# A change to a kernel

A Trainium2 kernel in raw Bass. Each change is traced through the code before it is run; then its result is given, and at the end why.

## The inputs

From the reference program:

~~~python
kernel_name = 'mk_adaln_d1_jaxref_r8_c0a7a7'
~~~

The reference program's inputs, by name, type and shape:

~~~text
L0_attn_qkv: float32 [4, 512, 256]
L0_attn_in_proj: float32 [768, 256]
L0_attn_in_proj_bias: float32 [768]
L0_attn_out_w: float32 [256, 256]
L0_attn_out_b: float32 [256]
L0_attn_alibi_slopes: float32 [16]
L0_ffn_gate_w: float32 [8, 256]
L0_ffn_w1: float32 [704, 256]
L0_ffn_w3: float32 [704, 256]
L0_ffn_w2: float32 [256, 704]
L0_ffn_a1: float32 [8, 16, 256]
L0_ffn_b1: float32 [8, 704, 16]
L0_ffn_a3: float32 [8, 16, 256]
L0_ffn_b3: float32 [8, 704, 16]
L0_ffn_a2: float32 [8, 16, 704]
L0_ffn_b2: float32 [8, 256, 16]
L0_c: float32 [4, 256]
L0_wmod: float32 [256, 1536]
~~~

## The kernel

This version passes the check below. Parts that the changes do not touch are left out, as marked.

~~~python
from contextlib import ExitStack
import concourse.bass as bass
from concourse import mybir
P = 128
ALU = mybir.AluOpType
ACT = mybir.ActivationFunctionType
BF16 = mybir.dt.bfloat16
F32 = mybir.dt.float32
U32 = mybir.dt.uint32
LN_EPS = 1e-5
GATE_FLOOR = 0.25
PROB_FLOOR = 1e-10
LORA_SCALE = 2.0
MASKED = -3e38
LN_SLOPE = 0.6931471805599453 / 2 ** 23
LN_AT_ZERO = (127 - 0.043) * 0.6931471805599453
def adaln_block(nc, x, wqkvT, bqk, bv, woT, bo, slopes, gateT, w13T, w2T, a13T, b13T, a2T, b2T, cT, wmod,
                consts, pos_rows, out):
    B, S, D = x.shape
    H = slopes.shape[0]
    DH = D // H
    F = w2T.shape[0]
    E = gateT.shape[1]
    KT = D // P
    NB = S // P
    G = 4
    NG = H // G
    NF = F // P
    FT = F - NF * P
    NFT = NF + 1
    NQK = 2 * KT
    SCALE = float(DH) ** -0.5
    assert (B, S, D, H, F, E) == (4, 512, 256, 16, 704, 8) and FT == 64 and b13T.shape[0] == P
    R_SLOPE = 6 * DH
    R_POS = R_SLOPE + 3
    R_NORM = R_SLOPE + 6
    R_ALL = R_SLOPE + 9
    Q_PART = (0, 0, 1, 0, 1, 2)
    K_PART = (0, 1, 0, 2, 1, 0)
    WIDTH1, WIDTH2 = (128, 256, 384, 512), (512, 384, 256, 128)
    START2 = (0, 512, 1024, 896)
    COLS = 1280
    def pair_units(kind, p):
        h = 2 * p
        if kind == "p1":
            return [[(h, 3, 0)], [(h, 2, 0), (h, 0, 384)], [(h + 1, 3, 0)], [(h + 1, 2, 0), (h + 1, 0, 384)], [(h, 1, 0), (h + 1, 1, 256)]]
        return [[(h, 2, 0), (h + 1, 2, 256)], [(h, 0, 0)], [(h, 1, 0), (h, 3, 384)], [(h + 1, 0, 0)], [(h + 1, 1, 0), (h + 1, 3, 384)]]
    PAIRS, LEAD = H // 2, 4
    UNITS = 5
    LSE_AFTER = 5
    units = []
    for p in range(PAIRS + LEAD):
        p2 = [("p2", (p - LEAD) * UNITS + i, u) for i, u in enumerate(pair_units("p2", p - LEAD))] if p >= LEAD else []
        p1 = [("p1", p * UNITS + i, u) for i, u in enumerate(pair_units("p1", p))] if p < PAIRS else []
        if p1 and p2:
            units += [u for both in zip(p2, p1) for u in both]
        else:
            units += p1 + p2
    for g in range(NG):
        end = [(kind, i) for kind, i, _ in units].index(("p1", 2 * UNITS * (g + 1) - 1))
        units.insert(end + 1 + LSE_AFTER, ("lse", g, None))
    place = {(kind, i): n for n, (kind, i, _) in enumerate(units)}
    NS = 2 * NFT
    HS = S // 2
    def attention_steps(engine, alone):
        late = {"act": {"p1": 2.1 if alone else 1.1, "p2": 0.4}, "dve": {"p1": 0.5}}.get(engine, {})
        floor_late, sum_late = (3.6, 5.9) if alone else (2.6, 3.9)
        steps = []
        if alone and engine in ("pe", "act", "dve"):
            steps += [] if engine == "dve" else [(20 + 4 * b + (1.5 if engine == "act" else 0), "gates", b) for b in range(B)]
            steps += [] if engine == "pe" else [(len(units) + (4.9 if engine == "act" else 4.7), "statistics", 0)]
        for n, (kind, i, parts) in enumerate(units):
            if kind == "lse":
                steps.append((n + {"pe": 0, "act": 0.6, "sp": 0.7, "dve": -LSE_AFTER + 1.7 + alone}[engine], kind, (n, i, parts)))
            elif engine in ("pe", "act") or kind == "p1" and engine == "dve":
                steps.append((n + late.get(kind, 0), kind, (n, i, parts)))
        for p in range(PAIRS):
            end1, end2 = place["p1", UNITS * p + 4], place["p2", UNITS * p + 4]
            if engine == "dve":
                steps.append((place["p2", UNITS * p + 2] + floor_late, "floor", 2 * p))
                steps.append((end2 + floor_late, "floor", 2 * p + 1))
            if p % 2:
                g = p // 2
                if engine in ("act", "dve"):
                    steps.append((end1 + (1.3 if engine == "act" else 1.2) + (1.0 if alone else 0), "norm", g))
                if engine == "pe":
                    steps += [(end2 + sum_late + 0.3 * j, "pv", (g, j)) for j in range(NB)]
                else:
                    steps.append((end2 + sum_late + 1.8, "pv", g))
        steps.append((len(units) + sum_late + 1.1, "y", 0))
        return steps
    def ffn_steps(engine, alone):
        steps = []
        own = engine == "pe"
        for n in range(NS):
            if alone:
                base, second, down = 2.0 * n, 2.0 * (n + 1) + 0.1, 2.0 * (n + 2) + 0.6
                pace = 0.08
            else:
                base = FIRST_BASE[n] if n < len(FIRST_BASE) else FIRST_BASE[-1] + STEP * (n - len(FIRST_BASE) + 1)
                second, down = base + 5.1, base + STEP + 3.1
                pace = 1.0
            if own:
                steps += [(base, "base", (n, 0)), (base + pace, "base", (n, 1)), (base + 2 * pace, "first", n), (second, "second", n),
                          (down, "down_t", n), (down + pace, "down_o", n)]
            else:
                steps += [(base + 2 * pace + 0.5, "first", n), (second + 0.5, "second", n)]
            if n % NFT == NFT - 1:
                steps.append((down + (0.5 if alone else 1.3), "weigh", n // NFT))
                steps.append((down + (0.7 if alone else 2.3), "result", n // NFT))
        return steps
    FIRST_BASE, STEP = (-9, -6, 1.1), 8.2
    def merged(engine, attention, ffn):
        return sorted((attention_steps(engine, not ffn) if attention else []) + (ffn_steps(engine, not attention) if ffn else []),
                      key=lambda step: step[0])
    def ring(ffn):
        return (0, 1, 2) if ffn else (0, 1, 2, 4, 5)
    with ExitStack() as ctx:
        def sb(name, shape, dt=F32):
            return ctx.enter_context(nc.sbuf_tensor(name, shape, dt))
        ps = ctx.enter_context(nc.psum_tensor("ps", [P, 8, 512], F32))
        ATT_BANK, FFN_BANK, T_BANK, OUT_BANK = 3, 4, 6, 7
        scratch = nc.dram_tensor("qk_scratch", (NQK * P, 3, S), BF16, kind="Internal").ap()
        const = sb("const", [P, 896])
# ... lines 125 to 137 left out
        gates = sb("gates", [P, B, 2, D])
# ... lines 139 to 149 left out
        QA, KA = sb("QA", [P, H, S], BF16), sb("KA", [P, H, S], BF16)
        V, Vsuf = sb("V", [P, NB, H, 32]), sb("Vsuf", [P, 2, H, 32])
        shift, zsum = sb("shift", [P, H, NB]), sb("zsum", [P, H, NB])
        zbits, logz, zinv = sb("zbits", [P, G * NB]), sb("logz", [P, G * NB]), sb("zinv", [P, G * NB])
        za, ze = sb("za", [P, G * NB]), sb("ze", [P, G * NB])
        lse, lse_r = sb("lse", [P, G * NB]), sb("lse_r", [P, G * NB])
        lse_p, lse_t = sb("lse_p", [P, 3, G * NB], BF16), sb("lse_t", [3 * G * NB, P], BF16)
        NPROB = 6
# ... lines 158 to 171 left out
        pickT = route[:, 0:4 * S].rearrange("p (k n) -> p k n", k=4)
        pickw = route[:, 4 * S:7 * S].rearrange("p (k n) -> p k n", k=3)
        um = route[:, 7 * S:11 * S].rearrange("p (k n) -> p k n", k=4)
        wmod_s = route[:, 0:KT * 6 * D].rearrange("p (k n) -> p k n", k=KT)
        select = route[0:B, 3072:3072 + B * P].rearrange("p (b n) -> p b n", b=B)
        g_abs, g_sgn, g_all = [route[0:B, c:c + 2 * D] for c in (3584, 4096, 4608)]
        sil, gw, tm = sb("sil", [P, 2, HS]), sb("gw", [P, 2, HS]), sb("tm", [P, 2, HS])
        act1, act2, gsum = sb("act1", [P, 2, HS]), sb("act2", [P, 2, HS]), sb("gsum", [P, 2, HS])
        per = dict(
            gbias_ready=1, x_biased=NB,
            ln1_now=2, ln1_xhat=NB, h1T_ps=KT, h1T_ready=KT,
            ln2_stat=NB, ln2_aggr=NB, ln2_veps=1, ln2_bits=1, ln2_log=1, ln2_seed=1, ln2_poly=8, ln2_xhat=NB, h2T_ps=KT, h2T_ready=KT,
            mod1_now=1, mod2_now=1, qk_ps=NQK, qk_evac=NQK, qk_hi=NQK, qk_res=NQK, qk_mid=NQK, qk_parts=NQK, v_ps=NB, v_ready=2 * NB,
            vsuf_mid=1, vsuf_ready=1, parts_a_out=32, parts_b_out=32, rows_a_landed=16 * 12, rows_b_landed=16 * 12,
            p1_ps=UNITS * PAIRS, p1_max=UNITS * PAIRS, p1_done=UNITS * PAIRS, zbits_ready=NG, log_ready=NG, lse_first=NG, zinv_ready=NG,
            log_poly=6 * NG, lse_ready=NG, lse_hi=NG, lse_res=NG, lse_mid=NG, lse_parts=NG,
            lse_ps=NG, lse_evac=NG, lse_landed=48 * NG, p2_ps=UNITS * PAIRS, p2_exp=UNITS * PAIRS, p2_ready=H, pv_ps=NG, att_ready=NG // 2,
            y_ps=NB, y_gated=NB, x1_ready=NB,
            logit_ps=1, logit_ready=1, top_ready=NB, topi_ready=NB, topf_ready=1, rdiff_ready=1, rexp_ready=1,
            rsum_ready=1, rw_ready=1, pick_ready=3, pick_ps=3, pickT_ready=4, pickd_ready=1, pickw_ready=2, u_ps=2, um_ready=4,
            fa_ps=NS, fa_tanh=NS, fa_gate=NS, fa_act=NS, fb_ps=NS, fb_tanh=NS, fb_gate=NS, fb_act=NS, gw_ready=2 * NS, gsum_ready=NS,
            down_ps=NS, tm_1=2, tm_2=2, tm_ready=2, o_ps=NB, o_gated=NB, o_ready=NB, store_done=16 * NB)
        for first in ("ln1a", "ln1b"):
            blocks = NB if first == "ln1a" else (B - 1) * NB
            per.update({f"{first}_stat": blocks, f"{first}_aggr": blocks, f"{first}_veps": 1, f"{first}_bits": 1, f"{first}_log": 1,
                        f"{first}_seed": 1, f"{first}_poly": 8})
        once = """const_in x_in x_rest_in c_in wmod_in wmod_rest_in wqkv_in small_in rows_in out_w_in zero_done ffn_in cs_ready select_ready
            mod_ps mod_evac modt_ready gate_ps gate_abs gate_sgn gate_neg gate_floor gate_rows gate_wide gates_ready sl_1 sl_2 sl_3 sl_4 sl_5
            slope_wide bq_scaled const_ready""".split()
        s = {n: ctx.enter_context(nc.semaphore(n)) for n in [*per, *once]}
        block = ctx.enter_context(nc.Block())
        QK_ORDER = (0, 2, 1, 3)
        def wait(eng, name, b, k):
            eng.wait_ge(s[name], b * per[name] + k)
        def wait_apart(eng, name, b, k):
            if isinstance(b, int):
                return wait(eng, name, b, k)
            value = eng.to_reg(b * per[name] + k)
            eng.wait_ge(s["const_ready"], 2)
            eng.wait_ge(s[name], value)
        def tile_cols(f):
            return (f * 2 * P, P) if f < NF else (NF * 2 * P, FT)
        def of_step(n):
            f, half = n % NFT, n // NFT
            return f, slice(half * HS, (half + 1) * HS), FFN_BANK + n % 2, n % 2, P if f < NF else FT
        @block.sync
        def _(sp):
            def load(dst, src, name):
                sp.dma_start(dst, src).then_inc(s[name], 16)
            xv = x.rearrange("b (i p) d -> p (b i) d", p=P)
            load(xs[:, 0:NB, :], xv[:, 0:NB, :], "x_in")
            load(c_t[:], cT.rearrange("(k p) b -> p k b", p=P), "c_in")
            load(const[:], consts, "const_in")
            load(wqkv[:], wqkvT.rearrange("(k p) n -> p k n", p=P), "wqkv_in")
            load(b_qk[:], bqk, "small_in")
            load(b_v[:], bv.rearrange("(o d) -> o d", o=1).to_broadcast([P, D]), "small_in")
            load(b_o[:], bo.rearrange("(o d) -> o d", o=1).to_broadcast([P, D]), "small_in")
            load(slope[:], slopes.rearrange("(h o) -> h o", o=1), "small_in")
            load(gate_w[:], gateT.rearrange("(k p) e -> p k e", p=P), "small_in")
            for i in range(3):
                load(QA[R_POS + i:R_POS + i + 1, :, :], pos_rows[0], "rows_in")
                load(KA[R_SLOPE + i:R_SLOPE + i + 1, :, :], pos_rows[0], "rows_in")
                load(KA[R_NORM + i:R_NORM + i + 1, :, :], pos_rows[1], "rows_in")
            load(xs[:, NB:, :], xv[:, NB:, :], "x_rest_in")
            sp.wait_ge(s["slope_wide"], 6)
            for i in range(3):
                load(QA[R_SLOPE + i:R_SLOPE + i + 1, :, :], slope_w[:, i, :], "rows_in")
                load(KA[R_POS + i:R_POS + i + 1, :, :], slope_w[:, 3 + i, :], "rows_in")
            def regroup(b):
                for half, written, landed in ((0, "parts_a_out", "rows_a_landed"), (1, "parts_b_out", "rows_b_landed")):
                    wait(sp, "qk_parts", b, 2 * half + 2)
                    for side in range(2):
                        t = side * KT + half
                        sp.dma_start(scratch[t * P:(t + 1) * P], qk_p[:, t, :, :]).then_inc(s[written], 16)
                    wait(sp, written, b, 32)
                    heads = slice(half * H // 2, (half + 1) * H // 2)
                    for side, dst, parts in ((0, QA, Q_PART), (1, KA, K_PART)):
                        t = side * KT + half
                        src = scratch[t * P:(t + 1) * P].rearrange("(h d) c q -> d h c q", d=DH)
                        for r, part in enumerate(parts):
                            sp.dma_start(dst[r * DH:(r + 1) * DH, heads, :], src[:, :, part, :]).then_inc(s[landed], 16)
            def run(ba, bf):
                for _, kind, n in merged("sp", ba is not None, bf is not None):
                    if kind == "lse":
                        n = n[1]
                        wait(sp, "lse_evac", ba, n + 1)
                        for i in range(3):
                            sp.dma_start(QA[R_NORM + i:R_NORM + i + 1, n * G:(n + 1) * G, :],
                                         lse_t[i * G * NB:(i + 1) * G * NB, :]).then_inc(s["lse_landed"], 16)
                    elif kind == "result":
                        for i in (2 * n, 2 * n + 1):
                            wait(sp, "o_ready", bf, i + 1)
                            sp.dma_start(out[bf, i * P:(i + 1) * P, :], xs[:, bf * NB + i, :]).then_inc(s["store_done"], 16)
            regroup(0)
            run(0, None)
            with sp.Fori(0, B - 1) as b:
                regroup(b + 1)
                run(b + 1, b)
            run(None, B - 1)
            sp.wait_ge(s["store_done"], B * per["store_done"])
        @block.gpsimd
        def _(pool):
            def load(dst, src, name):
                pool.dma_start(dst, src).then_inc(s[name], 16)
            wmod_v = wmod.rearrange("(k p) n -> p k n", p=P)
            load(wmod_s[:, :, 0:2 * D], wmod_v[:, :, 0:2 * D], "wmod_in")
            nc.gpsimd.memset(V[:], 0.0).then_inc(s["zero_done"], 1)
            nc.gpsimd.memset(w2[:], 0.0).then_inc(s["zero_done"], 1)
            nc.gpsimd.memset(a2[:], 0.0).then_inc(s["zero_done"], 1)
            nc.gpsimd.memset(floor_c[:], PROB_FLOOR).then_inc(s["zero_done"], 1)
            nc.gpsimd.memset(half_c[:], 0.5).then_inc(s["zero_done"], 1)
            pool.wait_ge(s["zero_done"], 3)
            load(wmod_s[:, :, 2 * D:], wmod_v[:, :, 2 * D:], "wmod_rest_in")
            wov = woT.rearrange("(g2 o c d) n -> o c d g2 n", g2=NG // 2, o=2, c=G)
            for odd in range(2):
                for c in range(G):
                    load(wo[32 * c + odd * DH:32 * c + (odd + 1) * DH, :, :], wov[odd, c], "out_w_in")
            load(w13[:], w13T.rearrange("(k p) n -> p k n", p=P), "ffn_in")
            load(b13[:], b13T, "ffn_in")
            load(a13[:], a13T.rearrange("(k p) n -> p k n", p=P), "ffn_in")
            load(w2[:, 0:NF, :], w2T[0:NF * P].rearrange("(f p) n -> p f n", p=P), "ffn_in")
            load(w2[0:FT, NF, :], w2T[NF * P:F], "ffn_in")
            load(a2[:, 0:NF, :], a2T[0:NF * P].rearrange("(f p) n -> p f n", p=P), "ffn_in")
            load(a2[0:FT, NF, :], a2T[NF * P:F], "ffn_in")
            load(b2[:], b2T, "ffn_in")
            def front(b):
                wait(pool, "v_ready", b, 2 * NB)
                nc.gpsimd.tensor_tensor(Vsuf[:, 1], V[:, 2], V[:, 3], ALU.add).then_inc(s["vsuf_mid"], 1)
                wait(pool, "vsuf_mid", b, 1)
                nc.gpsimd.tensor_tensor(Vsuf[:, 0], V[:, 1], Vsuf[:, 1], ALU.add).then_inc(s["vsuf_ready"], 1)
            def bias_of_y(b):
                nc.gpsimd.tensor_tensor(gbias, gates[:, b, 0, :], b_o[:], ALU.mult).then_inc(s["gbias_ready"], 1)
                wait(pool, "gbias_ready", b, 1)
                for i in range(NB):
                    nc.gpsimd.tensor_tensor(xs[:, b * NB + i, :], xs[:, b * NB + i, :], gbias, ALU.add).then_inc(s["x_biased"], 1)
            def routing(b):
                wait(pool, "pickT_ready", b, 2)
                nc.gpsimd.tensor_tensor(pickw[:, 2, :], pickT[:, 1, :], pickT[:, 0, :], ALU.subtract).then_inc(s["pickd_ready"], 1)
                wait(pool, "pickT_ready", b, 4)
                for k in range(2):
                    nc.gpsimd.tensor_tensor(pickw[:, k, :], pickT[:, k, :], pickT[:, 2 + k, :], ALU.mult).then_inc(s["pickw_ready"], 1)
            def ffn(b):
                routing(b)
                for n in range(NS):
                    f, cols, _, turn, m = of_step(n)
                    wait(pool, "fa_act", b, n + 1)
                    if n >= 1:
                        wait(pool, "gsum_ready", b, n)
                    nc.gpsimd.tensor_tensor(gw[0:m, 0, :], act1[0:m, turn, :], pickT[0:m, 2, cols], ALU.mult).then_inc(s["gw_ready"], 1)
                    wait(pool, "fb_act", b, n + 1)
                    nc.gpsimd.tensor_tensor(gw[0:m, 1, :], act2[0:m, turn, :], pickT[0:m, 3, cols], ALU.mult).then_inc(s["gw_ready"], 1)
                    wait(pool, "gw_ready", b, 2 * n + 2)
                    nc.gpsimd.tensor_tensor(gsum[0:m, turn, :], gw[0:m, 0, :], gw[0:m, 1, :], ALU.add).then_inc(s["gsum_ready"], 1)
            front(0)
            pool.wait_ge(s["gates_ready"], B)
            bias_of_y(0)
            with pool.Fori(0, B - 1) as b:
                front(b + 1)
                bias_of_y(b + 1)
                ffn(b)
            ffn(B - 1)
        @block.scalar
        def _(act):
            def seed(tag, b, cols):
                wait(act, f"{tag}_log", b, 1)
                nc.scalar.activation(rstd0[:, 0:cols], logv[:, 0:cols], ACT.Exp, scale=-0.5).then_inc(s[f"{tag}_seed"], 1)
            def modulate(b, n, dst, bank):
                wait(act, f"mod{n}_now", b, 1)
                for k in range(KT):
                    wait(act, f"h{n}T_ps", b, k + 1)
                    nc.scalar.activation(dst[:, k, :], ps[:, bank + k, :], ACT.Identity, scale=modc[:, n - 1, 1, k:k + 1],
                                         bias=modc[:, n - 1, 0, k:k + 1]).then_inc(s[f"h{n}T_ready"], 1)
            def evacuate_qk(b, n, t):
                wait(act, "qk_ps", b, n + 1)
                scale = SCALE if t < KT else 1.0
                nc.scalar.activation(qk_p[:, t, 0, :], ps[:, (n + 2) % 4, :], ACT.Identity, bias=b_qk[:, t:t + 1],
                                     scale=scale).then_inc(s["qk_hi"], 1)
                if n >= 2:
                    wait(act, "qk_res", b, n - 1)
                nc.scalar.activation(qk_f[:, n % 2, :], ps[:, (n + 2) % 4, :], ACT.Identity, bias=b_qk[:, t:t + 1],
                                     scale=scale).then_inc(s["qk_evac"], 1)
            def routing(b):
                wait(act, "rdiff_ready", b, 1)
                nc.scalar.activation(rexp[:], rdiff[:], ACT.Exp).then_inc(s["rexp_ready"], 1)
                for k in range(3):
                    bank = (5, 3, 5)[k]
                    wait(act, "pick_ps", b, k + 1)
                    nc.scalar.copy(pickT[:, k, :], ps[:, bank, :]).then_inc(s["pickT_ready"], 1)
                nc.scalar.activation(pickT[:, 3, :], ps[:, 5, :], ACT.Identity, scale=-1.0, bias=half_c[:]).then_inc(s["pickT_ready"], 1)
            def run(ba, bf):
                banks = ring(bf is not None)
                for _, kind, n in merged("act", ba is not None, bf is not None):
                    if kind == "p1":
                        at, i, parts = n
                        wait(act, "p1_max", ba, i + 1)
                        for h, blk, c in parts:
                            scores = ps[:, banks[at % len(banks)], c:c + WIDTH1[blk]]
                            last = nc.scalar.activation(scores, scores, ACT.Exp, scale=-1.0, bias=shift[:, h, blk:blk + 1],
                                                        accum_out=zsum[:, h, blk:blk + 1])
                        last.then_inc(s["p1_done"], 1)
                    elif kind == "gates":
                        act.wait_ge(s["gate_wide"], n + 1)
                        nc.scalar.copy(gates[:, n].rearrange("p a d -> p (a d)"), ps[:, 6 + n % 2, :]).then_inc(s["gates_ready"], 1)
                    elif kind == "statistics":
                        seed("ln1b", 0, (B - 1) * NB)
                    elif kind == "norm":
                        wait(act, "log_ready", ba, n + 1)
                        nc.scalar.activation(zinv[:], logz[:], ACT.Exp, scale=-1.0).then_inc(s["zinv_ready"], 1)
                    elif kind == "lse":
                        at, n, _ = n
                        wait(act, "lse_ps", ba, n + 1)
                        if n >= 1:
                            wait(act, "lse_landed", ba, 48 * n)
                        nc.scalar.copy(lse_t[:], ps[:, banks[at % len(banks)], :].bitcast(BF16)[0:3 * G * NB, 0:P]).then_inc(s["lse_evac"], 1)
                    elif kind == "p2":
                        at, i, parts = n
                        p, u = i // UNITS, i % UNITS
                        slot = 2 * p % NPROB
                        wait(act, "p2_ps", ba, i + 1)
                        if 2 * p >= NPROB:
                            wait(act, "pv_ps", ba, (2 * p - NPROB) // G + 1)
                        if u:
                            v = u - 1
                            nc.scalar.activation(prob[:, slot + v // 2, (v % 2) * 512:(v % 2 + 1) * 512], ps[:, banks[at % len(banks)], :],
                                                 ACT.Exp).then_inc(s["p2_exp"], 1)
                        else:
                            nc.scalar.activation(prob[:, slot:slot + 2, 1024:1280], ps[:, banks[at % len(banks)], :].rearrange("p (h n) -> p h n", h=2),
                                                 ACT.Exp).then_inc(s["p2_exp"], 1)
                    elif kind == "pv" and n % 2:
                        wait(act, "pv_ps", ba, n + 1)
                        nc.scalar.copy(att[:, n // 2, :], ps[:, ATT_BANK, :]).then_inc(s["att_ready"], 1)
                    elif kind in ("first", "second"):
                        f, cols, bank, turn, m = of_step(n)
                        slot, x_ = (0, "fa") if kind == "first" else (1, "fb")
                        wait(act, x_ + "_ps", bf, n + 1)
                        if n >= 1:
                            wait(act, x_ + "_act", bf, n)
                        nc.scalar.activation(sil[0:m, slot, :], ps[0:m, bank, 0:HS], ACT.Tanh, scale=0.5).then_inc(s[x_ + "_tanh"], 1)
# ... lines 410 to 430 left out
        def _(dve):
# ... lines 432 to 462 left out
            def normalise(b, n, xhat, mv, rstd):
                for i in range(NB):
                    nc.vector.tensor_scalar(xhat[:, i, :], xs[:, b * NB + i, :], mv[:, i, 0:1], rstd[:, i:i + 1],
                                            ALU.subtract, ALU.mult).then_inc(s[f"ln{n}_xhat"], 1)
            def mod_of(b, n):
                nc.vector.tensor_copy(modc[:, n - 1].rearrange("p a k -> p (a k)"),
                                      mod_t[:, 2 * n - 2:2 * n].rearrange("p a k b -> p (a k) b")[:, :, b]).then_inc(s[f"mod{n}_now"], 1)
            def split_qk(b, n, t):
                wait(dve, "qk_evac", b, n + 1)
                wait(dve, "qk_hi", b, n + 1)
                if n:
                    wait(dve, "qk_parts", b, n)
                nc.vector.tensor_tensor(qk_r, qk_f[:, n % 2, :], qk_p[:, t, 0, :], ALU.subtract).then_inc(s["qk_res"], 1)
                wait(dve, "qk_res", b, n + 1)
                nc.vector.tensor_copy(qk_p[:, t, 1, :], qk_r).then_inc(s["qk_mid"], 1)
                wait(dve, "qk_mid", b, n + 1)
                nc.vector.tensor_tensor(qk_p[:, t, 2, :], qk_r, qk_p[:, t, 1, :], ALU.subtract).then_inc(s["qk_parts"], 1)
            def evacuate_v(b):
                for i in range(NB):
                    wait(dve, "v_ps", b, i // 2 * 2 + 2)
                    dst = V[:, i].rearrange("p (g2 o c) d -> p g2 o c d", g2=NG // 2, o=2)
                    src = ps[:, 2 + i // 2, (i % 2) * D:(i % 2 + 1) * D].rearrange("p (g2 o c d) -> p g2 o c d", g2=NG // 2, o=2, c=G)
                    bias = b_v[:].rearrange("p (g2 o c d) -> p g2 o c d", g2=NG // 2, o=2, c=G)
                    for odd in range(2):
                        nc.vector.tensor_tensor(dst[:, :, odd, :, odd * DH:(odd + 1) * DH], src[:, :, odd], bias[:, :, odd],
                                                ALU.add).then_inc(s["v_ready"], 1)
            def routing(b):
                wait(dve, "logit_ps", b, 1)
                nc.vector.tensor_copy(logit[:].rearrange("p i e -> p (i e)"), ps[:, 5, 0:NB * E]).then_inc(s["logit_ready"], 1)
                wait_apart(dve, "logit_ready", b, 1)
                for i in range(NB):
                    nc.vector.max(top[:, i, :], logit[:, i, :]).then_inc(s["top_ready"], 1)
                for i in range(NB):
                    wait_apart(dve, "top_ready", b, i + 1)
                    nc.vector.max_index(top_i[:, i, :], top[:, i, :], logit[:, i, :]).then_inc(s["topi_ready"], 1)
                nc.vector.tensor_tensor(rdiff[:], top[:, :, 1], top[:, :, 0], ALU.subtract).then_inc(s["rdiff_ready"], 1)
                wait(dve, "topi_ready", b, NB)
                nc.vector.tensor_copy(top_f[:], top_i[:, :, 0:2]).then_inc(s["topf_ready"], 1)
                wait(dve, "topf_ready", b, 1)
                for k in range(2):
                    for i in range(NB):
                        last = nc.vector.tensor_scalar(pick[:, k, i, :], ecol, top_f[:, i, k:k + 1], LORA_SCALE, ALU.is_equal, ALU.mult)
                    last.then_inc(s["pick_ready"], 1)
                wait(dve, "rexp_ready", b, 1)
                nc.vector.tensor_scalar(rsum[:], rexp[:], 1.0, 2.0, ALU.add, ALU.mult).then_inc(s["rsum_ready"], 1)
                wait(dve, "rsum_ready", b, 1)
                nc.vector.reciprocal(rw[:], rsum[:]).then_inc(s["rw_ready"], 1)
                wait(dve, "rw_ready", b, 1)
                for i in range(NB):
                    last = nc.vector.tensor_scalar(pick[:, 2, i, :], ecol, 0.0, rw[:, i:i + 1], ALU.mult, ALU.add)
                last.then_inc(s["pick_ready"], 1)
                wait(dve, "u_ps", b, 2)
                wait(dve, "pickT_ready", b, 1)
                for k in range(2):
                    nc.vector.tensor_tensor(um[:, k, :], ps[:, 6 + k, :], pickT[:, 0, :], ALU.mult).then_inc(s["um_ready"], 1)
                wait(dve, "pickd_ready", b, 1)
                for k in range(2):
                    nc.vector.tensor_tensor(um[:, 2 + k, :], ps[:, 6 + k, :], pickw[:, 2, :], ALU.mult).then_inc(s["um_ready"], 1)
            def run(ba, bf):
                banks = ring(bf is not None)
                for _, kind, n in merged("dve", ba is not None, bf is not None):
                    if kind == "p1":
                        at, i, parts = n
                        wait_apart(dve, "p1_ps", ba, i + 1)
                        for h, blk, c in parts:
                            scores = ps[:, banks[at % len(banks)], c:c + WIDTH1[blk]]
                            last = nc.vector.tensor_tensor_reduce(out=scores, in0=scores, in1=qmask[:, S - WIDTH1[blk]:S], scale=-1.0,
                                                                  scalar=3.3e38, op0=ALU.add, op1=ALU.min, accum_out=shift[:, h, blk:blk + 1])
                        last.then_inc(s["p1_max"], 1)
                    elif kind == "norm":
                        z = zsum[:, G * n:G * (n + 1), :].rearrange("p h i -> p (h i)")
                        wait(dve, "p1_done", ba, 2 * UNITS * (n + 1))
                        nc.vector.tensor_copy(zbits[:], z.bitcast(U32)).then_inc(s["zbits_ready"], 1)
                        wait(dve, "zbits_ready", ba, n + 1)
                        nc.vector.tensor_scalar(logz[:], zbits[:], LN_SLOPE, -LN_AT_ZERO, ALU.mult, ALU.add).then_inc(s["log_ready"], 1)
                        wait(dve, "log_ready", ba, n + 1)
                        nc.vector.tensor_tensor(lse[:], shift[:, G * n:G * (n + 1), :].rearrange("p h i -> p (h i)"), logz[:],
                                                ALU.subtract).then_inc(s["lse_first"], 1)
                    elif kind == "lse":
                        n = n[1]
                        z = zsum[:, G * n:G * (n + 1), :].rearrange("p h i -> p (h i)")
                        wait(dve, "zinv_ready", ba, n + 1)
                        nc.vector.tensor_tensor(za[:], z, zinv[:], ALU.mult).then_inc(s["log_poly"], 1)
                        wait(dve, "log_poly", ba, 6 * n + 1)
                        nc.vector.tensor_scalar(ze[:], za[:], 1.0, None, ALU.subtract).then_inc(s["log_poly"], 1)
                        wait(dve, "log_poly", ba, 6 * n + 2)
                        nc.vector.tensor_scalar(za[:], ze[:], -1 / 4, 1 / 3, ALU.mult, ALU.add).then_inc(s["log_poly"], 1)
                        wait(dve, "log_poly", ba, 6 * n + 3)
                        nc.vector.tensor_tensor(za[:], za[:], ze[:], ALU.mult).then_inc(s["log_poly"], 1)
                        wait(dve, "log_poly", ba, 6 * n + 4)
                        nc.vector.scalar_tensor_tensor(out=za[:], in0=za[:], scalar=-1 / 2, in1=ze[:], op0=ALU.add, op1=ALU.mult).then_inc(s["log_poly"], 1)
                        wait(dve, "log_poly", ba, 6 * n + 5)
                        nc.vector.scalar_tensor_tensor(out=za[:], in0=za[:], scalar=1.0, in1=ze[:], op0=ALU.add, op1=ALU.mult).then_inc(s["log_poly"], 1)
                        wait(dve, "log_poly", ba, 6 * n + 6)
                        nc.vector.tensor_tensor(lse[:], lse[:], za[:], ALU.subtract).then_inc(s["lse_ready"], 1)
                        wait(dve, "lse_ready", ba, n + 1)
                        nc.vector.tensor_copy(lse_p[:, 0, :], lse[:]).then_inc(s["lse_hi"], 1)
                        wait(dve, "lse_hi", ba, n + 1)
                        nc.vector.tensor_tensor(lse_r[:], lse[:], lse_p[:, 0, :], ALU.subtract).then_inc(s["lse_res"], 1)
                        wait(dve, "lse_res", ba, n + 1)
                        nc.vector.tensor_copy(lse_p[:, 1, :], lse_r[:]).then_inc(s["lse_mid"], 1)
                        wait(dve, "lse_mid", ba, n + 1)
                        nc.vector.tensor_tensor(lse_p[:, 2, :], lse_r[:], lse_p[:, 1, :], ALU.subtract).then_inc(s["lse_parts"], 1)
                    elif kind == "floor":
                        slot = n % NPROB
                        wait(dve, "p2_exp", ba, UNITS * (n // 2) + 3 + 2 * (n % 2))
                        nc.vector.tensor_scalar(prob[:, slot, :], prob[:, slot, :], PROB_FLOOR, None, ALU.max).then_inc(s["p2_ready"], 1)
                    elif kind == "statistics":
                        dve.wait_ge(s["x_rest_in"], 16)
                        row_stats("ln1b", 0, NB, (B - 1) * NB, mv1[:, NB:], rstd1[:, NB:])
                    elif kind == "y":
                        wait(dve, "x_biased", ba, NB)
                        for t in range(NB // 2):
                            wait(dve, "y_ps", ba, 2 * t + 2)
                            if t:
# ... lines 578 to 581 left out
                            for i in (2 * t, 2 * t + 1):
                                wait(dve, "y_gated", ba, i + 1)
                                nc.vector.tensor_tensor(xs[:, ba * NB + i, :], xs[:, ba * NB + i, :], ysb[:, i % 2, :],
                                                        ALU.add).then_inc(s["x1_ready"], 1)
                    elif kind in ("first", "second"):
                        f, cols, bank, turn, m = of_step(n)
# ... lines 588 to 590 left out
                        nc.vector.scalar_tensor_tensor(out=sil[m0:m0 + m, slot, :], in0=sil[0:m, slot, :], scalar=1.0, in1=ps[0:m, bank, 0:HS],
                                                       op0=ALU.add, op1=ALU.mult).then_inc(s[x_ + "_gate"], 1)
                        wait(dve, x_ + "_gate", bf, n + 1)
                        if n >= 2:
                            wait(dve, "down_ps", bf, n - 1)
                        h3 = ps[:, bank, HS:2 * HS] if f < NF else ps[FT:2 * FT, bank, 0:HS]
                        nc.vector.tensor_tensor(dst[0:m, turn, :], h3, sil[m0:m0 + m, slot, :], ALU.mult).then_inc(s[x_ + "_act"], 1)
                    elif kind == "weigh":
                        cols = slice(n * HS, (n + 1) * HS)
                        wait(dve, "down_ps", bf, NFT * (n + 1))
                        wait(dve, "pickw_ready", bf, 2)
                        if n:
                            wait(dve, "o_ps", bf, 2)
                        nc.vector.tensor_tensor(tm[:, 0, :], ps[:, T_BANK, 0:HS], pickw[:, 0, cols], ALU.mult).then_inc(s["tm_1"], 1)
                        nc.vector.tensor_tensor(tm[:, 1, :], ps[:, T_BANK, HS:2 * HS], pickw[:, 1, cols], ALU.mult).then_inc(s["tm_2"], 1)
                        wait(dve, "tm_2", bf, n + 1)
                        nc.vector.tensor_tensor(tm[:, 0, :], tm[:, 0, :], tm[:, 1, :], ALU.add).then_inc(s["tm_ready"], 1)
                    elif kind == "result":
                        wait(dve, "o_ps", bf, 2 * n + 2)
# ... lines 610 to 614 left out
                        for i in (2 * n, 2 * n + 1):
                            wait(dve, "o_gated", bf, i + 1)
                            nc.vector.tensor_tensor(xs[:, bf * NB + i, :], xs[:, bf * NB + i, :], osb[:, i % 2, :],
                                                    ALU.add).then_inc(s["o_ready"], 1)
            dve.wait_ge(s["x_in"], 16)
            row_stats("ln1a", 0, 0, NB, mv1[:, 0:NB], rstd1[:, 0:NB])
# ... lines 621 to 687 left out
            def transposes(b, n, xhat, bank):
                for k in range(KT):
                    for i in range(NB):
                        wait(pe, f"ln{n}_xhat", b, i + 1)
                        last = nc.tensor.transpose(ps[:, bank + k, i * P:(i + 1) * P], xhat[:, i, k * P:(k + 1) * P], ident)
                    last.then_inc(s[f"h{n}T_ps"], 1)
            def front(b):
                transposes(b, 1, xhat1, 0)
                wait(pe, "h1T_ready", b, KT)
                for n, t in enumerate(QK_ORDER):
                    for k in range(KT):
                        last = mm(ps[:, (n + 2) % 4, :], wqkv[:, k, t * P:(t + 1) * P], hT[:, k, :], start=k == 0, stop=k == KT - 1)
                    last.then_inc(s["qk_ps"], 1)
                wait(pe, "qk_evac", b, 2)
                for i in range(NB):
                    for k in range(KT):
                        last = mm(ps[:, 2 + i // 2, (i % 2) * D:(i % 2 + 1) * D], hT[:, k, i * P:(i + 1) * P],
                                  wqkv[:, k, 2 * D:3 * D], start=k == 0, stop=k == KT - 1)
                    last.then_inc(s["v_ps"], 1)
            def targets(n):
                f, _, bank, _, _ = of_step(n)
                c0, _ = tile_cols(f)
                return [(ps[:, bank, 0:HS], c0), (ps[:, bank, HS:2 * HS], c0 + P)][:2 if f < NF else 1]
# ... lines 711 to 852 left out
            def modulation(a, chunk):
                for t in range(KT):
                    for k in range(KT):
                        last = mm(ps[:, 4, (a * KT + t) * B:(a * KT + t + 1) * B], wmod_s[:, k, chunk * D + t * P:chunk * D + (t + 1) * P],
                                  c_silu[:, k, :], start=k == 0, stop=k == KT - 1)
                return last
# ... lines 859 to 887 left out
_OUT = (4, 512, 256)
def kernel(L0_attn_qkv, L0_attn_in_proj, L0_attn_in_proj_bias, L0_attn_out_w, L0_attn_out_b, L0_attn_alibi_slopes, L0_ffn_gate_w,
# ... lines 890 to 898 left out
    E, R, D = a["a1"].shape
    F = a["w1"].shape[0]
    def pair(u, v):
        cuts = list(range(0, F, 128))
        return np.concatenate([m[:, n:n + 128] for n in cuts for m in (u, v)], axis=1)
    def ranks(w):
        return w.transpose(0, 2, 1).reshape(E * R, w.shape[1])
# ... lines 906 to 920 left out
    for name, v in arrays.items():
        v = np.ascontiguousarray(v)
        feed[f"in_{name}"] = v
        args.append(nc.dram_tensor(f"in_{name}", v.shape, mybir.dt.from_np(v.dtype), kind="ExternalInput").ap())
    args.append(nc.dram_tensor("result", _OUT, F32, kind="ExternalOutput").ap())
# ... lines 926 to 928 left out
~~~

## The check

Each version is built for the chip and then run in the instruction-level simulator with its race detector on. The run must end, and the outputs must be finite and agree with the reference within bounds. A version can fail by a data race, a semaphore race, a deadlock, NaN or inf, wrong values, a read of memory that it has not written, or a refusal by the build. The simulator fills memory that was never written with NaN and refuses most reads of bytes that still belong to an earlier tile.

## Change 1, to the kernel above

~~~diff
--- before.py
+++ after.py
@@ -62,54 +62,55 @@
     place = {(kind, i): n for n, (kind, i, _) in enumerate(units)}
     NS = 2 * NFT
     HS = S // 2
+    ALONE = dict(act_p1=2.1, act_p2=0.4, dve_p1=0.5, floor=3.6, pv=5.9, pv_pace=0.3, act_pv=1.8, log=2.2, y=1.1,
+                 base=0, step=2.0, pace=0.08, slot2=2.1, down=4.6, after_1=0.5, after_2=0.5, weigh=0.5, result=0.7)
+    BESIDE = dict(act_p1=1.1, act_p2=0.4, dve_p1=0.5, floor=2.6, pv=3.9, pv_pace=0.3, act_pv=1.8, log=1.2, y=1.1,
+                  base=1.1, step=8.2, pace=1.0, slot2=5.1, down=11.3, after_1=0.5, after_2=0.5, weigh=1.3, result=2.3)
     def attention_steps(engine, alone):
-        late = {"act": {"p1": 2.1 if alone else 1.1, "p2": 0.4}, "dve": {"p1": 0.5}}.get(engine, {})
-        floor_late, sum_late = (3.6, 5.9) if alone else (2.6, 3.9)
-        steps = []
-        if alone and engine in ("pe", "act", "dve"):
-            steps += [] if engine == "dve" else [(20 + 4 * b + (1.5 if engine == "act" else 0), "gates", b) for b in range(B)]
-            steps += [] if engine == "pe" else [(len(units) + (4.9 if engine == "act" else 4.7), "statistics", 0)]
+        at = ALONE if alone else BESIDE
+        late = {"act": {"p1": at["act_p1"], "p2": at["act_p2"]}, "dve": {"p1": at["dve_p1"]}}.get(engine, {})
+        end = len(units) + at["pv"] + at["y"]
+        steps = [(end, "y", 0)]
+        if alone and engine in ("pe", "act"):
+            steps += [(20 + 4 * b + (1.5 if engine == "act" else 0), "gates", b) for b in range(B)]
+        if alone and engine in ("act", "dve"):
+            steps.append((end - 2.3 + (0.2 if engine == "act" else 0), "statistics", 0))
         for n, (kind, i, parts) in enumerate(units):
-            if kind == "lse":
-                steps.append((n + {"pe": 0, "act": 0.6, "sp": 0.7, "dve": -LSE_AFTER + 1.7 + alone}[engine], kind, (n, i, parts)))
+            if kind == "lse" and engine != "dve":
+                steps.append((n + {"pe": 0, "act": 0.6, "sp": 0.7, "pool": -LSE_AFTER + at["log"] + 0.5}[engine], kind, (n, i, parts)))
             elif engine in ("pe", "act") or kind == "p1" and engine == "dve":
                 steps.append((n + late.get(kind, 0), kind, (n, i, parts)))
         for p in range(PAIRS):
             end1, end2 = place["p1", UNITS * p + 4], place["p2", UNITS * p + 4]
             if engine == "dve":
-                steps.append((place["p2", UNITS * p + 2] + floor_late, "floor", 2 * p))
-                steps.append((end2 + floor_late, "floor", 2 * p + 1))
+                steps.append((place["p2", UNITS * p + 2] + at["floor"], "floor", 2 * p))
+                steps.append((end2 + at["floor"], "floor", 2 * p + 1))
             if p % 2:
                 g = p // 2
-                if engine in ("act", "dve"):
-                    steps.append((end1 + (1.3 if engine == "act" else 1.2) + (1.0 if alone else 0), "norm", g))
+                if engine in ("act", "pool"):
+                    steps.append((end1 + at["log"] + (0.1 if engine == "act" else 0), "norm", g))
                 if engine == "pe":
-                    steps += [(end2 + sum_late + 0.3 * j, "pv", (g, j)) for j in range(NB)]
-                else:
-                    steps.append((end2 + sum_late + 1.8, "pv", g))
-        steps.append((len(units) + sum_late + 1.1, "y", 0))
+                    steps += [(end2 + at["pv"] + at["pv_pace"] * j, "pv", (g, j)) for j in range(NB)]
+                elif engine == "act":
+                    steps.append((end2 + at["pv"] + at["act_pv"], "pv", g))
         return steps
     def ffn_steps(engine, alone):
+        at = ALONE if alone else BESIDE
         steps = []
-        own = engine == "pe"
         for n in range(NS):
-            if alone:
-                base, second, down = 2.0 * n, 2.0 * (n + 1) + 0.1, 2.0 * (n + 2) + 0.6
-                pace = 0.08
-            else:
-                base = FIRST_BASE[n] if n < len(FIRST_BASE) else FIRST_BASE[-1] + STEP * (n - len(FIRST_BASE) + 1)
-                second, down = base + 5.1, base + STEP + 3.1
-                pace = 1.0
-            if own:
+            base = at["base"] + at["step"] * n
+            if not alone:
+                base = (-9, -6)[n] if n < 2 else base - 2 * at["step"]
+            second, down, pace = base + at["slot2"], base + at["down"], at["pace"]
+            if engine == "pe":
                 steps += [(base, "base", (n, 0)), (base + pace, "base", (n, 1)), (base + 2 * pace, "first", n), (second, "second", n),
                           (down, "down_t", n), (down + pace, "down_o", n)]
             else:
-                steps += [(base + 2 * pace + 0.5, "first", n), (second + 0.5, "second", n)]
+                steps += [(base + 2 * pace + at["after_1"], "first", n), (second + at["after_2"], "second", n)]
             if n % NFT == NFT - 1:
-                steps.append((down + (0.5 if alone else 1.3), "weigh", n // NFT))
-                steps.append((down + (0.7 if alone else 2.3), "result", n // NFT))
+                steps.append((down + at["weigh"], "weigh", n // NFT))
+                steps.append((down + at["result"], "result", n // NFT))
         return steps
-    FIRST_BASE, STEP = (-9, -6, 1.1), 8.2
     def merged(engine, attention, ffn):
         return sorted((attention_steps(engine, not ffn) if attention else []) + (ffn_steps(engine, not attention) if ffn else []),
                       key=lambda step: step[0])
@@ -184,7 +185,7 @@
             mod1_now=1, mod2_now=1, qk_ps=NQK, qk_evac=NQK, qk_hi=NQK, qk_res=NQK, qk_mid=NQK, qk_parts=NQK, v_ps=NB, v_ready=2 * NB,
             vsuf_mid=1, vsuf_ready=1, parts_a_out=32, parts_b_out=32, rows_a_landed=16 * 12, rows_b_landed=16 * 12,
             p1_ps=UNITS * PAIRS, p1_max=UNITS * PAIRS, p1_done=UNITS * PAIRS, zbits_ready=NG, log_ready=NG, lse_first=NG, zinv_ready=NG,
-            log_poly=6 * NG, lse_ready=NG, lse_hi=NG, lse_res=NG, lse_mid=NG, lse_parts=NG,
+            log_poly=8 * NG, lse_ready=NG, lse_hi=NG, lse_res=NG, lse_mid=NG, lse_parts=NG,
             lse_ps=NG, lse_evac=NG, lse_landed=48 * NG, p2_ps=UNITS * PAIRS, p2_exp=UNITS * PAIRS, p2_ready=H, pv_ps=NG, att_ready=NG // 2,
             y_ps=NB, y_gated=NB, x1_ready=NB,
             logit_ps=1, logit_ready=1, top_ready=NB, topi_ready=NB, topf_ready=1, rdiff_ready=1, rexp_ready=1,
@@ -310,26 +311,69 @@
                 wait(pool, "pickT_ready", b, 4)
                 for k in range(2):
                     nc.gpsimd.tensor_tensor(pickw[:, k, :], pickT[:, k, :], pickT[:, 2 + k, :], ALU.mult).then_inc(s["pickw_ready"], 1)
-            def ffn(b):
-                routing(b)
-                for n in range(NS):
-                    f, cols, _, turn, m = of_step(n)
-                    wait(pool, "fa_act", b, n + 1)
-                    if n >= 1:
-                        wait(pool, "gsum_ready", b, n)
-                    nc.gpsimd.tensor_tensor(gw[0:m, 0, :], act1[0:m, turn, :], pickT[0:m, 2, cols], ALU.mult).then_inc(s["gw_ready"], 1)
-                    wait(pool, "fb_act", b, n + 1)
-                    nc.gpsimd.tensor_tensor(gw[0:m, 1, :], act2[0:m, turn, :], pickT[0:m, 3, cols], ALU.mult).then_inc(s["gw_ready"], 1)
-                    wait(pool, "gw_ready", b, 2 * n + 2)
-                    nc.gpsimd.tensor_tensor(gsum[0:m, turn, :], gw[0:m, 0, :], gw[0:m, 1, :], ALU.add).then_inc(s["gsum_ready"], 1)
+            def run(ba, bf):
+                for _, kind, n in merged("pool", ba is not None, bf is not None):
+                    if kind == "norm":
+                        z = zsum[:, G * n:G * (n + 1), :].rearrange("p h i -> p (h i)")
+                        wait_apart(pool, "p1_done", ba, 2 * UNITS * (n + 1))
+                        nc.gpsimd.tensor_copy(zbits[:], z.bitcast(U32)).then_inc(s["zbits_ready"], 1)
+                        wait_apart(pool, "zbits_ready", ba, n + 1)
+                        nc.gpsimd.tensor_scalar(logz[:], zbits[:], LN_SLOPE, -LN_AT_ZERO, ALU.mult, ALU.add).then_inc(s["log_ready"], 1)
+                        wait_apart(pool, "log_ready", ba, n + 1)
+                        nc.gpsimd.tensor_tensor(lse[:], shift[:, G * n:G * (n + 1), :].rearrange("p h i -> p (h i)"), logz[:],
+                                                ALU.subtract).then_inc(s["lse_first"], 1)
+                    elif kind == "lse":
+                        n = n[1]
+                        z = zsum[:, G * n:G * (n + 1), :].rearrange("p h i -> p (h i)")
+                        wait_apart(pool, "zinv_ready", ba, n + 1)
+                        nc.gpsimd.tensor_tensor(za[:], z, zinv[:], ALU.mult).then_inc(s["log_poly"], 1)
+                        wait_apart(pool, "log_poly", ba, 8 * n + 1)
+                        nc.gpsimd.tensor_scalar(ze[:], za[:], 1.0, None, ALU.subtract).then_inc(s["log_poly"], 1)
+                        wait_apart(pool, "log_poly", ba, 8 * n + 2)
+                        nc.gpsimd.tensor_scalar(za[:], ze[:], -1 / 4, 1 / 3, ALU.mult, ALU.add).then_inc(s["log_poly"], 1)
+                        wait_apart(pool, "log_poly", ba, 8 * n + 3)
+                        nc.gpsimd.tensor_tensor(za[:], za[:], ze[:], ALU.mult).then_inc(s["log_poly"], 1)
+                        wait_apart(pool, "log_poly", ba, 8 * n + 4)
+                        nc.gpsimd.tensor_scalar(za[:], za[:], -1 / 2, None, ALU.add).then_inc(s["log_poly"], 1)
+                        wait_apart(pool, "log_poly", ba, 8 * n + 5)
+                        nc.gpsimd.tensor_tensor(za[:], za[:], ze[:], ALU.mult).then_inc(s["log_poly"], 1)
+                        wait_apart(pool, "log_poly", ba, 8 * n + 6)
+                        nc.gpsimd.tensor_scalar(za[:], za[:], 1.0, None, ALU.add).then_inc(s["log_poly"], 1)
+                        wait_apart(pool, "log_poly", ba, 8 * n + 7)
+                        nc.gpsimd.tensor_tensor(za[:], za[:], ze[:], ALU.mult).then_inc(s["log_poly"], 1)
+                        wait_apart(pool, "log_poly", ba, 8 * n + 8)
+                        nc.gpsimd.tensor_tensor(lse[:], lse[:], za[:], ALU.subtract).then_inc(s["lse_ready"], 1)
+                        wait_apart(pool, "lse_ready", ba, n + 1)
+                        nc.gpsimd.tensor_copy(lse_p[:, 0, :], lse[:]).then_inc(s["lse_hi"], 1)
+                        wait_apart(pool, "lse_hi", ba, n + 1)
+                        nc.gpsimd.tensor_tensor(lse_r[:], lse[:], lse_p[:, 0, :], ALU.subtract).then_inc(s["lse_res"], 1)
+                        wait_apart(pool, "lse_res", ba, n + 1)
+                        nc.gpsimd.tensor_copy(lse_p[:, 1, :], lse_r[:]).then_inc(s["lse_mid"], 1)
+                        wait_apart(pool, "lse_mid", ba, n + 1)
+                        nc.gpsimd.tensor_tensor(lse_p[:, 2, :], lse_r[:], lse_p[:, 1, :], ALU.subtract).then_inc(s["lse_parts"], 1)
+                    elif kind == "first":
+                        f, cols, _, turn, m = of_step(n)
+                        wait(pool, "fa_act", bf, n + 1)
+                        if n >= 1:
+                            wait(pool, "gsum_ready", bf, n)
+                        nc.gpsimd.tensor_tensor(gw[0:m, 0, :], act1[0:m, turn, :], pickT[0:m, 2, cols], ALU.mult).then_inc(s["gw_ready"], 1)
+                    elif kind == "second":
+                        f, cols, _, turn, m = of_step(n)
+                        wait(pool, "fb_act", bf, n + 1)
+                        nc.gpsimd.tensor_tensor(gw[0:m, 1, :], act2[0:m, turn, :], pickT[0:m, 3, cols], ALU.mult).then_inc(s["gw_ready"], 1)
+                        wait(pool, "gw_ready", bf, 2 * n + 2)
+                        nc.gpsimd.tensor_tensor(gsum[0:m, turn, :], gw[0:m, 0, :], gw[0:m, 1, :], ALU.add).then_inc(s["gsum_ready"], 1)
             front(0)
+            run(0, None)
             pool.wait_ge(s["gates_ready"], B)
             bias_of_y(0)
             with pool.Fori(0, B - 1) as b:
                 front(b + 1)
                 bias_of_y(b + 1)
-                ffn(b)
-            ffn(B - 1)
+                routing(b)
+                run(b + 1, b)
+            routing(B - 1)
+            run(None, B - 1)
         @block.scalar
         def _(act):
             def seed(tag, b, cols):
@@ -529,40 +573,6 @@
                             last = nc.vector.tensor_tensor_reduce(out=scores, in0=scores, in1=qmask[:, S - WIDTH1[blk]:S], scale=-1.0,
                                                                   scalar=3.3e38, op0=ALU.add, op1=ALU.min, accum_out=shift[:, h, blk:blk + 1])
                         last.then_inc(s["p1_max"], 1)
-                    elif kind == "norm":
-                        z = zsum[:, G * n:G * (n + 1), :].rearrange("p h i -> p (h i)")
-                        wait(dve, "p1_done", ba, 2 * UNITS * (n + 1))
-                        nc.vector.tensor_copy(zbits[:], z.bitcast(U32)).then_inc(s["zbits_ready"], 1)
-                        wait(dve, "zbits_ready", ba, n + 1)
-                        nc.vector.tensor_scalar(logz[:], zbits[:], LN_SLOPE, -LN_AT_ZERO, ALU.mult, ALU.add).then_inc(s["log_ready"], 1)
-                        wait(dve, "log_ready", ba, n + 1)
-                        nc.vector.tensor_tensor(lse[:], shift[:, G * n:G * (n + 1), :].rearrange("p h i -> p (h i)"), logz[:],
-                                                ALU.subtract).then_inc(s["lse_first"], 1)
-                    elif kind == "lse":
-                        n = n[1]
-                        z = zsum[:, G * n:G * (n + 1), :].rearrange("p h i -> p (h i)")
-                        wait(dve, "zinv_ready", ba, n + 1)
-                        nc.vector.tensor_tensor(za[:], z, zinv[:], ALU.mult).then_inc(s["log_poly"], 1)
-                        wait(dve, "log_poly", ba, 6 * n + 1)
-                        nc.vector.tensor_scalar(ze[:], za[:], 1.0, None, ALU.subtract).then_inc(s["log_poly"], 1)
-                        wait(dve, "log_poly", ba, 6 * n + 2)
-                        nc.vector.tensor_scalar(za[:], ze[:], -1 / 4, 1 / 3, ALU.mult, ALU.add).then_inc(s["log_poly"], 1)
-                        wait(dve, "log_poly", ba, 6 * n + 3)
-                        nc.vector.tensor_tensor(za[:], za[:], ze[:], ALU.mult).then_inc(s["log_poly"], 1)
-                        wait(dve, "log_poly", ba, 6 * n + 4)
-                        nc.vector.scalar_tensor_tensor(out=za[:], in0=za[:], scalar=-1 / 2, in1=ze[:], op0=ALU.add, op1=ALU.mult).then_inc(s["log_poly"], 1)
-                        wait(dve, "log_poly", ba, 6 * n + 5)
-                        nc.vector.scalar_tensor_tensor(out=za[:], in0=za[:], scalar=1.0, in1=ze[:], op0=ALU.add, op1=ALU.mult).then_inc(s["log_poly"], 1)
-                        wait(dve, "log_poly", ba, 6 * n + 6)
-                        nc.vector.tensor_tensor(lse[:], lse[:], za[:], ALU.subtract).then_inc(s["lse_ready"], 1)
-                        wait(dve, "lse_ready", ba, n + 1)
-                        nc.vector.tensor_copy(lse_p[:, 0, :], lse[:]).then_inc(s["lse_hi"], 1)
-                        wait(dve, "lse_hi", ba, n + 1)
-                        nc.vector.tensor_tensor(lse_r[:], lse[:], lse_p[:, 0, :], ALU.subtract).then_inc(s["lse_res"], 1)
-                        wait(dve, "lse_res", ba, n + 1)
-                        nc.vector.tensor_copy(lse_p[:, 1, :], lse_r[:]).then_inc(s["lse_mid"], 1)
-                        wait(dve, "lse_mid", ba, n + 1)
-                        nc.vector.tensor_tensor(lse_p[:, 2, :], lse_r[:], lse_p[:, 1, :], ALU.subtract).then_inc(s["lse_parts"], 1)
                     elif kind == "floor":
                         slot = n % NPROB
                         wait(dve, "p2_exp", ba, UNITS * (n // 2) + 3 + 2 * (n % 2))
~~~

### Trace

1. Hunk list.
- Schedule hunk: the constants move into `ALONE`/`BESIDE`. `attention_steps` gives "norm" and "lse" to "pool" in place of "dve". "statistics", "y" and the `ffn_steps` keys are rewritten, and `FIRST_BASE`/`STEP` go.
- Semaphore hunk: `log_poly` goes from 6*NG to 8*NG.
- gpsimd hunk: `ffn(b)` is replaced by `run(ba, bf)`, which walks merged steps "norm", "lse", "first", "second". It touches zsum, shift, zbits, logz, zinv, za, ze, lse, lse_r, lse_p, gw, gsum. `run(0, None)` now precedes `bias_of_y(0)`, and `routing` is called before each FFN run.
- vector hunk: the "norm" and "lse" branches go, with their waits on `p1_done`, `zinv_ready`, `log_poly`, `lse_*`.

2. Attention keys. Does any printed key change by accident? Alone, `end` = len+5.9+1.1 = len+7.0. "statistics" is at len+4.7 (dve) and len+4.9 (act), the old values. ACT "norm" is end1+2.3 alone and end1+1.3 beside, as before. Floors (3.6/2.6) and pv (5.9/3.9) match. For dve, a "lse" unit now fails the first test and also fails `kind == "p1"`, so no step is made. These values agree.

3. FFN keys. Alone: base 2n, second 2n+2.1, down 2n+4.6, equal to the old formulas. Beside: n=0 gives -9, n=1 gives -6, n=2 gives 1.1+16.4-16.4 = 1.1, n=3 gives 9.3. second = base+5.1 and down = base+11.3, again as before. Rounding could break an exact tie differently, for instance PE "second" at 39.0 against unit 39, but those touch banks 4/5 against ring 0..2, and no printed wait links them.

4. Pool log chain, operands. zsum, shift and the small tiles come from `sb(...)`, so SBUF; the Trainium skill's PSUM page bars GpSimd from PSUM, and no moved operand is there. The two `scalar_tensor_tensor` steps are each split into `tensor_scalar` and `tensor_tensor`: za = (za - 1/2)*ze, then (za + 1)*ze. The waits run 8n+1 .. 8n+8, and eight increments per group are made: za, ze, za, za, za, za, za, za. For n=3 the last wait is 32 = 8*NG. The count matches.

5. Cross-engine reads. Does Pool read shift and zsum after they are written? `wait_apart(pool, "p1_done", ba, 2 * UNITS * (n + 1))` waits for 10(n+1) units, the two pairs of group n. ACT had waited on `p1_max` before each, so DVE's shift is also covered. This closes.

6. Overwrites between groups. lse_p of group n is read on PE, and Pool rewrites it in group n+1 after `zinv_ready` n+2. ACT makes that increment in "norm" n+1, at end1(n+1)+1.3 or more. ACT ran "lse" n, with `wait(act, "lse_ps", ba, n + 1)`, at about end1(n)+6.6. Ten or more units separate the two ends, so ACT had seen the transpose. zinv is rewritten by ACT only after `log_ready` n+2, which Pool posts after its own log_poly waits on za of group n. Both close.

7. `wait_apart` on Pool with a Fori index adds a wait of `const_ready` >= 2. DVE already makes the same wait for `p1_ps` in the loop, so the value is reached. No hang from that.

8. `bias_of_y(0)` now follows `run(0, None)`. DVE's "y" waits `x_biased` NB, and Pool's run(0, None) needs only p1_done and zinv_ready, which come before y. `gates_ready` comes from ACT "gates" steps within the same run. No cycle there. The definition of gbias is left out.

9. Pool FFN order. The removed loop did, for each n: gw half 0, gw half 1, gsum, then the next n. Now "first" and "second" are separate steps sorted by key. Does "first" n+1 always come after "second" n? The code of "first" has `if n >= 1: wait(pool, "gsum_ready", bf, n)`, and gsum_ready is raised only at the end of "second", on the same Pool queue.
Alone: second 0 at 2.1+0.5 = 2.6; first 1 at 2+0.16+0.5 = 2.66. The order is right by 0.06, and for later n the same gap holds.
Beside: `steps += [(base + 2 * pace + at["after_1"], "first", n), (second + at["after_2"], "second", n)]`.
- n=0: base -9, first at -9+2+0.5 = -6.5; second at -9+5.1+0.5 = -3.4.
- n=1: base -6, first at -6+2+0.5 = -3.5; second at -0.4.
- n=2: base 1.1, first at 3.6; second at 6.7.
- n=11: base 74.9, first at 77.4, after second 10 at 66.7+5.6 = 72.3.
Sorted: first 0 (-6.5), first 1 (-3.5), second 0 (-3.4), second 1 (-0.4). So first 1 precedes second 0.

10. Follow it in the first Fori trip, run(1, 0), bf = 0. first 0 waits `fa_act` >= 1 and issues gw half 0. first 1 waits `fa_act` >= 2, then `gsum_ready` >= 0*12+1 = 1. The only printed increment of gsum_ready is in "second" 0, which stands behind this wait in Pool's own in-order stream. The count is 0, since run(0, None) has no FFN steps. Pool stops there.

11. Could another engine raise it? PE's `down` lines are left out, but the semaphore marks gsum being written, and the printed writer is Pool alone. For the old DVE and ACT the interleaving first 0, first 1, second 0 was harmless: ACT waits `fa_act` n for "first" and `fb_act` n for "second", each slot by itself. Pool has one chain across both, so the order that suits those engines does not suit it.

12. Consequences. PE's down of step 0 needs gsum 0, and Pool never reaches "norm" in that run, so `log_ready` for batch 1 is never posted. The prologue passes alone, because there are no FFN steps in it.

13. Weighing. The log chain's buffers, counts and engine operands hold up. The self-wait on `gsum_ready` is certain on every schedule, because it lies in the program order of one queue. The forecast is a hang in the first trip of the loop, at Pool's "first" of step 1.

Verdict before the run: it deadlocks (chance of passing: 3 in 100).

### Result

The version deadlocked.

~~~text
DeadlockException: Deadlock detected!
simulate(): machine quiescent with 19 timeline(s) still parked — deadlock:
  Core 0: PL waits for an instruction of its own.
  The program has branches, so an instruction said to be still to come may never run.
  Core 0: PL is stuck at I-511 (TensorTensor, kernel.py:359): gsum_ready (Sem181) is 0 and must be >= 1. PL I-519 (TensorTensor, kernel.py:365) would add 1, but comes 3 instructions after this wait, on the same engine; 23 more instructions would add to it.
  Core 0: SP is 
~~~

## Trying a fix

Steps 9 and 10 found it: PL's I-511 is gw half 0 of step 1, and I-519, the first gsum, comes behind it, so gsum_ready stays 0. The message is cut at SP. Pool needs each step's three operations together; doing them at "second" keeps the schedule and wait.

~~~diff
--- before.py
+++ after.py
@@ -352,5 +352,5 @@
                         wait_apart(pool, "lse_mid", ba, n + 1)
                         nc.gpsimd.tensor_tensor(lse_p[:, 2, :], lse_r[:], lse_p[:, 1, :], ALU.subtract).then_inc(s["lse_parts"], 1)
-                    elif kind == "first":
+                    elif kind == "second":
                         f, cols, _, turn, m = of_step(n)
                         wait(pool, "fa_act", bf, n + 1)
@@ -358,6 +358,4 @@
                             wait(pool, "gsum_ready", bf, n)
                         nc.gpsimd.tensor_tensor(gw[0:m, 0, :], act1[0:m, turn, :], pickT[0:m, 2, cols], ALU.mult).then_inc(s["gw_ready"], 1)
-                    elif kind == "second":
-                        f, cols, _, turn, m = of_step(n)
                         wait(pool, "fb_act", bf, n + 1)
                         nc.gpsimd.tensor_tensor(gw[0:m, 1, :], act2[0:m, turn, :], pickT[0:m, 3, cols], ALU.mult).then_inc(s["gw_ready"], 1)
~~~

Pool now runs gw half 0, half 1 and gsum for each n before the next, the removed loop's order, with counts unchanged. Beside attention, DVE's "second" has the same key and PE's down comes 5.7 later, so no wait points forward on the printed keys. The risk is a fault that the hang hid: a race of the moved log chain in the loop, or a clash with left-out lines. The printed orderings make a pass likely. Chance of passing: 82 in 100.

The patched version passed the check.

The run confirms that the self-wait was the deadlock and that nothing behind it fails the check; the patched version was not run on a chip. It cures the fault. "Pool needs each step's three operations together" claims too much: "first" of n+1 after "second" of n is enough, so a later "first" key for Pool, still before "second" of the same step, would also do. Given up is issuing gw half 0 before "second", ahead of log-chain steps.

## Why change 1 failed

A wait placed ahead of its only increment in one engine's program order is never met. The code decides that here, since Pool alone raises `gsum_ready`. Before the change, `for n in range(NS)` finished both halves and the sum of one step before the next step's wait. A chip would hang as well: the Trainium skill's PSUM page calls the GpSimdE queue strict FIFO, so the later increment cannot overtake the wait.

The trace in hindsight. Step 9 decided it, by sorting the Pool keys with numbers, and step 10 followed the order to the stuck wait. The recount holds: NS = 12, and the message's one increment plus 23 more make the 24 of two FFN runs, the loop body's and the last one, which fits Pool being the only writer as step 11 supposed. Step 12's claim that PE's down of step 0 needs gsum 0 rests on left-out lines; the printed message does not reach it. The pass of the patched version bears out, for the simulator only, steps 4 to 8 on the moved log chain, the extra `const_ready` wait and the later `bias_of_y(0)`.

To carry over. When a loop on one engine is split into steps ordered by sort keys, compute the keys, the irregular first ones included, and check that every wait that only this engine's own increments can meet still comes after enough of them in its program order.
